# A change to a kernel

A Trainium2 kernel in raw Bass. Each change is traced through the code before it is run; then its result is given, and at the end why.

## The inputs

From the reference program:

~~~python
kernel_name = 'mk_macaron_d1_jaxref_r4_5ff95c'
~~~

The reference program's inputs, by name, type and shape:

~~~text
L0_attn_x: float32 [4, 2048, 256]
L0_attn_W_q: float32 [256, 256]
L0_attn_W_k: float32 [256, 256]
L0_attn_W_v: float32 [256, 256]
L0_attn_W_g: float32 [256, 256]
L0_attn_W_o: float32 [256, 256]
L0_attn_log_decay: float32 [256]
L0_ffn_norm_g: float32 [256]
L0_ffn_norm_b: float32 [256]
L0_ffn_slot_g: float32 [256]
L0_ffn_slot_b: float32 [256]
L0_ffn_scale: float32 [1]
L0_ffn_slot_embeds: float32 [16, 64, 256]
L0_ffn_Wg: float32 [16, 256, 512]
L0_ffn_bg: float32 [16, 512]
L0_ffn_Wu: float32 [16, 256, 512]
L0_ffn_bu: float32 [16, 512]
L0_ffn_Wd: float32 [16, 512, 256]
L0_ffn_bd: float32 [16, 256]
~~~

## The kernel

This version passes the check below. Parts that the changes do not touch are left out, as marked.

~~~python
from contextlib import ExitStack
import concourse.bass as bass
from concourse import mybir
F32 = mybir.dt.float32
F32R = mybir.dt.float32r
ALU = mybir.AluOpType
ACT = mybir.ActivationFunctionType
AX_X = mybir.AxisListType.X
P = 128
B, T, D = 4, 2048, 256
E, S, F = 16, 64, 512
CHUNK = 32
EPS = 1e-5
KD = D // P
KF = F // P
SL = E * S
NSC = SL // P
GT = 4
GN = GT * P
NG = T // GN
BANK = 512
HB = SL // BANK
DMA = 16
class Scope:
# ... lines 25 to 27 left out
    def sb(self, name, shape, dt=F32):
        return self.ctx.enter_context(self.nc.sbuf_tensor(self.tag + name, shape, dt))
    def ps(self, name, shape):
        return self.ctx.enter_context(self.nc.psum_tensor(self.tag + name, shape, F32))
    def sem(self, name):
        self.sems.append(self.nc.alloc_semaphore(self.tag + name))
        return self.sems[-1]
# ... lines 35 to 40 left out
def dve_wait(dve, c, sem, value):
    dve.wait_ge(sem, value)
    dve.memset(c["dve_carrier"][:, :], 0.0)
def pool_wait(pool, c, sem, value, col=0):
    pool.wait_ge(sem, value)
    pool.tensor_tensor(c["pool_carrier"][:, col:col + 1], c["minus_half"][:, 0:1], c["minus_half"][:, 0:1], ALU.add)
def setup_stage(nc, c, prm):
    with ExitStack() as ctx:
        al = Scope(nc, ctx, "su_")
# ... lines 50 to 56 left out
        loads, const_done, ident_zero = al.sem("loads"), al.sem("const_done"), al.sem("ident_zero")
        stats_done, mv_done, var_done = al.sem("stats_done"), al.sem("mv_done"), al.sem("var_done")
        rstd_done, emb_step, emb_done = al.sem("rstd_done"), al.sem("emb_step"), al.sem("emb_done")
        tr_done, hi_done, lo_done = al.sem("tr_done"), al.sem("hi_done"), al.sem("lo_done")
        bias_tr, bias_done = al.sem("bias_tr"), al.sem("bias_done")
# ... lines 62 to 82 left out
        def _(pool):
            pool.memset(c["ones"][:, :], 1.0).then_inc(const_done, 1)
            pool.memset(c["minus_half"][:, :], -0.5).then_inc(const_done, 1)
            pool.memset(c["ident"][:, :], 0.0).then_inc(ident_zero, 1)
            pool.wait_ge(ident_zero, 1)
            pool.affine_select(out=c["ident"][:, :], in_=c["ident"][:, :], compare_op=ALU.not_equal, fill=1.0,
                               base=0, pattern=[[-1, P]], channel_multiplier=1).then_inc(const_done, 1)
            pool.wait_ge(mv_done, NSC)
            pool.tensor_scalar(var_eps[:, :], mv[:, :, 1], 1.0, EPS, ALU.mult, ALU.add).then_inc(var_done, 1)
# ... lines 92 to 95 left out
        def _(dve):
# ... lines 97 to 111 left out
            dve.tensor_tensor(emb[:, :, :], emb[:, :, :], slot_b[:, :].unsqueeze(1).to_broadcast([P, NSC, D]),
                              ALU.add).then_inc(emb_step, 1)
# ... lines 114 to 121 left out
            dve.tensor_reduce(c["slot_shift"][:, :], shifted[:, :, :], AX_X, ALU.add).then_inc(emb_step, 1)
# ... lines 123 to 128 left out
        def _(pe):
            pe.wait_ge(const_done, 3)
            pe.wait_ge(emb_done, 1)
            for n in range(KD * HB):
# ... lines 133 to 135 left out
                for j in range(BANK // P):
                    mm = pe.transpose(tr[n % 2][:, j * P:(j + 1) * P], emb[:, h * (BANK // P) + j, k * P:(k + 1) * P],
                                      c["ident"][:, :])
                mm.then_inc(tr_done, 1)
            pe.wait_ge(lo_done, KD * HB)
            for i in range(2):
                mm = pe.transpose(tr[0][:, i * E * KF:(i + 1) * E * KF], bias_rows[:, i, :],
                                  c["ident"][0:E * KF, 0:E * KF])
            mm.then_inc(bias_tr, 1)
# ... lines 145 to 152 left out
def route_stage(nc, c, tag, x_in, slots, neg_row_max, logits_dram, xn_dram):
    with ExitStack() as ctx:
        al = Scope(nc, ctx, tag)
        lt = al.sb("lt", [P, NG, NSC, GN])
        et = al.sb("et", [P, NSC, GN])
        xin = [al.sb(f"xin{i}", [P, GT, D]) for i in range(2)]
        over_chunks = al.sb("over_chunks", [P, GN])
        xT_hi = [al.sb(f"xT_hi{i}", [P, KD, GN], F32R) for i in range(2)]
        xT_lo = [al.sb(f"xT_lo{i}", [P, KD, GN], F32R) for i in range(2)]
        xback = [al.sb(f"xback{i}", [P, GT, D]) for i in range(2)]
        xs_hi = [al.sb(f"xs_hi{i}", [P, D], F32R) for i in range(2)]
        xs_lo = [al.sb(f"xs_lo{i}", [P, D], F32R) for i in range(2)]
        e_hi = [al.sb(f"e_hi{i}", [P, SL], F32R) for i in range(2)]
# ... lines 166 to 169 left out
        gmax, neg_max = al.sb("gmax", [P, NSC, NG]), al.sb("neg_max", [P, NSC])
        gsum, tsum, inv = al.sb("gsum", [P, NSC, NG]), al.sb("tsum", [P, NSC]), al.sb("inv", [P, NSC])
        ps_l = [al.ps(f"ps_l{i}", [P, BANK]) for i in range(2)]
        ps_t = [al.ps(f"ps_t{i}", [P, BANK]) for i in range(HB)]
        ps_s = [al.ps(f"ps_s{i}", [P, BANK]) for i in range(KD * HB)]
        x_loaded = [al.sem(f"x_loaded{i}") for i in range(2)]
        xn_stored = [al.sem(f"xn_stored{i}") for i in range(2)]
        xback_loaded = [al.sem(f"xback_loaded{i}") for i in range(2)]
        lt_stored = [al.sem(f"lt_stored{g}") for g in range(NG)]
        stats_done, mv_done, var_done, rstd_done = (al.sem(n) for n in ("stats_done", "mv_done", "var_done", "rstd_done"))
        xn_done, chunk_max, row_tr, row_max_done = (al.sem(n) for n in ("xn_done", "chunk_max", "row_tr", "row_max_done"))
# ... lines 181 to 192 stand in the diff
                emit(b, True, True)
            emit(B - 1, True, True)
            emit(B, False, True)
        def exp_of(g, fill):
            return et if fill else lt[:, g, :, :]
        def exists(b, g, ahead):
            return not isinstance(b, int) or b * NG + g + ahead <= LAST
        @block.sync
        def _(sp):
# ... lines 202 to 218 left out
            def emit(b, fill, drain):
                for g in range(NG):
                    i = b * NG + g
                    par = (g + 1) % 2
                    if drain and (fill or g < NG - 1):
                        load_back(i, par)
                    if fill and not drain and g == NG - 1:
                        sp.wait_ge(xn_stored[0], DMA)
                        sp.dma_start(xback[0][:, :, :], xn_dram[0]).then_inc(xback_loaded[0], DMA)
                    if fill and exists(b, g, 3):
# ... lines 229 to 231 left out
                    if fill and exists(b, g, 2):
                        store_xn(i + 2, g % 2)
                    if fill:
                        sp.wait_ge(logit_out, NSC * (i + 1))
                        sp.dma_start(logits_dram[i], lt[:, g, :, :]).then_inc(lt_stored[g], DMA)
            batches(sp, emit)
            for s in lt_stored:
# ... lines 239 to 242 left out
        def _(pool):
            def norm_scale(i, par):
                pool_wait(pool, c, mv_done, GT * (i + 1))
                pool.tensor_scalar(var_eps[par][:, :], mv[par][:, :, 1], 1.0 + EPS, EPS * EPS,
                                   ALU.mult, ALU.add).then_inc(var_done, 1)
                pool.wait_ge(var_done, i + 1)
                pool.tensor_tensor(rstd[par][:, :], var_eps[par][:, :], c["minus_half"][:, 0:GT],
                                   ALU.pow).then_inc(rstd_done, 1)
            def normalize(i, par):
                pool_wait(pool, c, rstd_done, i + 1, 1)
                for t in range(GT):
                    last = pool.tensor_scalar(xin[par][:, t, :], xin[par][:, t, :], mv[par][:, t, 0:1],
                                              rstd[par][:, t:t + 1], ALU.subtract, ALU.mult)
                last.then_inc(xn_done, 1)
            norm_scale(0, 0)
# ... lines 258 to 266 stand in the diff
            for s in (xs_done, tsum_done, scaled, e_lo_done):
                dve.sem_inc(s, 1)
            def token_stats(i, par):
# ... lines 270 to 273 left out
                for t in range(GT):
                    dve.bn_aggr(mv[par][:, t, :], stats[par][:, t, :]).then_inc(mv_done, 1)
            def transposed_lo(i, par, k):
# ... lines 277 to 297 stand in the diff
                                  ALU.max, negate=True).then_inc(row_max_done, 1)
            def token_parts(j, par, t):
                dve.wait_ge(xs_hi_done, GT * j + t + 1)
                dve.tensor_tensor(xs_lo[t % 2][:, :], xback[par][:, t, :], rd(xs_hi[t % 2][:, :]),
                                  ALU.subtract).then_inc(xs_done, 1)
            def exp_lo(j, t, h):
                n = HB * (GT * j + t) + h
                dve.wait_ge(e_hi_done, n + 1)
                dve.tensor_tensor(e_lo[t % 2][:, h * BANK:(h + 1) * BANK], ps_t[h][:, :],
                                  rd(e_hi[t % 2][:, h * BANK:(h + 1) * BANK]), ALU.subtract).then_inc(e_lo_done, 1)
            def normalize(i):
                dve.wait_ge(rstd_done, i + 1)
                dve.wait_ge(mv_done, GT * (i + 1))
                for t in range(GT):
                    last = dve.tensor_scalar(xin[i][:, t, :], xin[i][:, t, :], mv[i][:, t, 0:1],
                                             rstd[i][:, t:t + 1], ALU.subtract, ALU.mult)
                last.then_inc(xn_done, 1)
            token_stats(0, 0)
            token_stats(1, 1)
            normalize(0)
            normalize(1)
            for k in range(KD):
                transposed_lo(0, 0, k)
            def emit(b, fill, drain):
# ... lines 322 to 350 stand in the diff
                        dve.tensor_reduce(tsum[:, :], gsum[:, :, :], AX_X, ALU.add).then_inc(tsum_done, 1)
                        dve.wait_ge(tsum_done, 1 + b)
                        dve.reciprocal(inv[:, :], tsum[:, :]).then_inc(inv_done, 1)
                        dve.wait_ge(inv_done, b)
                        dve.wait_ge(inv_mm, 1 + HB * (b - 1))
                        dve.tensor_tensor(diag[:, :, :], c["ident"][:, :].unsqueeze(1).to_broadcast([P, NSC, P]),
# ... lines 357 to 375 stand in the diff
                            dve.wait_ge(inv_out, 1 + HB * b)
                            for k in range(KD):
# ... lines 378 to 384 left out
        @block.scalar
        def _(act):
# ... lines 387 to 392 stand in the diff
                                   accum_out=gsum[:, sc, g:g + 1]).then_inc(exp_done, 1)
            act.sem_inc(inv_out, 1)
            for k in range(KD):
                transposed_hi(0, 0, k)
            def emit(b, fill, drain):
# ... lines 398 to 409 stand in the diff
                                act.wait_ge(xback_loaded[g % 2], DMA * (j // 2 + 1))
                            act.wait_ge(dispatched, 1 + GT * j + max(t - 1, 0))
                            act.activation(xs_hi[t % 2][:, :], xback[g % 2][:, t, :], ACT.Copy).then_inc(xs_hi_done, 1)
                            for h in range(HB):
# ... lines 414 to 419 stand in the diff
                                exponentials(g + 1, False, range(3 * t, min(3 * t + 3, NSC)))
                        if g == NG - 1:
                            act.wait_ge(scaled, 1 + KD * HB * (b - 1))
                            for h in range(HB):
                                act.wait_ge(inv_mm, 1 + HB * (b - 1) + h + 1)
# ... lines 425 to 437 stand in the diff
                                act.wait_ge(scaled, 1 + KD * HB * (b - 1) + HB * k + h + 1)
                                half = slots[:, k, h * (E // HB):(h + 1) * (E // HB), b - 1, :]
                                act.activation(half, half, ACT.Identity, bias=c["shift"][:, k:k + 1],
# ... lines 441 to 443 left out
        def _(pe):
            def transpose_tokens(i, par):
                pe.wait_ge(xn_done, i + 1)
                for k in range(KD):
                    for t in range(GT):
                        mm = pe.transpose(ps_t[k][:, t * P:(t + 1) * P], xin[par][:, t, k * P:(k + 1) * P],
                                          c["ident"][:, :])
                    mm.then_inc(xT_tr, 1)
            def logits(i, par, sc, start_of_phase):
                if sc == 0:
# ... lines 454 to 459 stand in the diff
                    pe.matmul(ps_l[sc % 2][:, :], c["emb_hi"][:, k, cols], xT_lo[par][:, k, :], start=False, stop=False)
                    mm = pe.matmul(ps_l[sc % 2][:, :], c["emb_lo"][:, k, cols], xT_hi[par][:, k, :],
                                   start=False, stop=k == KD - 1)
                mm.then_inc(logit_mm, 1)
            def transpose_row_max(i):
                pe.wait_ge(chunk_max, (NSC - 1) * (i + 1))
                for t in range(GT):
                    mm = pe.transpose(ps_t[0][:, t * P:(t + 1) * P], over_chunks[:, t * P:(t + 1) * P], c["ident"][:, :])
                mm.then_inc(row_tr, 1)
            def transpose_exp(j, g, t, fill):
                for h in range(HB):
                    for n in range(BANK // P):
                        mm = pe.transpose(ps_t[h][:, n * P:(n + 1) * P],
                                          exp_of(g, fill)[:, h * (BANK // P) + n, t * P:(t + 1) * P], c["ident"][:, :])
                    mm.then_inc(e_tr, 1)
            def dispatch(b, g, j, t):
# ... lines 476 to 481 left out
                for k in range(KD):
                    cols = slice(k * P, (k + 1) * P)
                    for h in range(HB):
                        half = slice(h * BANK, (h + 1) * BANK)
                        pe.matmul(ps_s[k * HB + h][:, :], xs_hi[t % 2][:, cols], e_hi[t % 2][:, half], start=start, stop=False)
                        pe.matmul(ps_s[k * HB + h][:, :], xs_hi[t % 2][:, cols], e_lo[t % 2][:, half], start=False, stop=False)
                    for h in range(HB):
                        half = slice(h * BANK, (h + 1) * BANK)
                        mm = pe.matmul(ps_s[k * HB + h][:, :], xs_lo[t % 2][:, cols], e_hi[t % 2][:, half],
                                       start=False, stop=stop)
                mm.then_inc(dispatched, 1)
# ... lines 493 to 495 left out
            def emit(b, fill, drain):
                for g in range(NG):
                    i = b * NG + g
                    j = i - NG
# ... lines 500 to 506 stand in the diff
                            pe.wait_ge(row_max_done, i)
                        if drain:
                            pe.wait_ge(e_lo_done, 1 + HB * GT * j)
# ... lines 510 to 516 stand in the diff
                        if nxt:
                            pe.wait_ge(xT_lo_done, KD * (i + 2))
                        else:
# ... lines 520 to 523 left out
                        transpose_exp(j, g, 0, fill)
                    mm(3)
                    mm(4)
                    for t in range(GT):
                        if drain:
                            pe.wait_ge(e_lo_done, 1 + HB * (GT * j + t + 1))
                            if t < GT - 1:
                                transpose_exp(j, g, t + 1, fill)
                            elif g == NG - 1:
                                pe.wait_ge(diag_done, b)
                                for h in range(HB):
                                    pe.matmul(ps_t[h][:, :], c["ones"][:, :],
                                              diag[:, h * (BANK // P):(h + 1) * (BANK // P), :],
                                              start=True, stop=True).then_inc(inv_mm, 1)
                            elif not fill:
                                pe.wait_ge(exp_done, NSC * (j + 2))
                                transpose_exp(j + 1, g + 1, 0, False)
# ... lines 541 to 547 stand in the diff
                            pe.wait_ge(inv_out, 1 + HB * b)
                        transpose_row_max(i)
            batches(pe, emit)
def expert_stage(nc, c, tag, prm, slots, eout):
    with ExitStack() as ctx:
        al = Scope(nc, ctx, tag)
# ... lines 554 to 568 left out
        gate_up_loaded = [al.sem(f"gate_up_loaded{q}") for q in range(2)]
        down_loaded = [al.sem(f"down_loaded{q}") for q in range(2)]
        bd_loaded = [al.sem(f"bd_loaded{q}") for q in range(2)]
        names = ("gate_up_hi", "gate_lo", "up_lo", "down_hi", "down_lo", "in_hi_done", "in_lo_done", "hidden_mm",
                 "gelu_done", "hidden_out", "h_hi_done", "h_lo_done", "down_mm", "eout_done")
        (gate_up_hi, gate_lo, up_lo, down_hi, down_lo, in_hi_done, in_lo_done, hidden_mm,
         gelu_done, hidden_out, h_hi_done, h_lo_done, down_mm, eout_done) = (al.sem(n) for n in names)
# ... lines 576 to 578 left out
        def pairs(eng, emit):
            emit(0, True)
            with eng.Fori(1, E // 2) as pair:
                emit(pair, False)
        @block.sync
        def _(sp):
# ... lines 585 to 589 left out
            def emit(pair, first):
                for q in range(2):
                    e = 2 * pair + q
# ... lines 593 to 599 left out
                    if not first:
                        load_bias(e - 2, q, isinstance(pair, int) and pair == 1)
            emit(0, True)
            emit(1, False)
            with sp.Fori(2, E // 2) as pair:
                emit(pair, False)
# ... lines 606 to 608 left out
        def _(pool):
            def emit(pair, first):
                for q in range(2):
                    e = 2 * pair + q
# ... lines 613 to 617 left out
                    pool_wait(pool, c, down_loaded[q], DMA * (pair + 1))
                    pool.tensor_scalar(hi["d"][q][:, :, :], raw["d"][q][:, :, :], 1.0, 0.0, ALU.mult, ALU.add).then_inc(down_hi, 1)
# ... lines 620 to 624 left out
        def _(act):
            def weights_hi(e, pair, q, first):
                act.wait_ge(gate_up_loaded[q], 2 * DMA * (pair + 1))
# ... lines 628 to 634 left out
            def emit(pair, first, last):
                for q in range(2):
                    e = 2 * pair + q
                    if not (last and q == 1):
                        weights_hi(e + 1, pair + q, 1 - q, first and q == 0)
                    for f in range(KF):
# ... lines 641 to 643 left out
                        act.activation(gel[q][:, f, :], ps_h[f][:, 0:R], ACT.Gelu,
                                       bias=c["biases"][:, bass.ds(e * KF + f, 1)]).then_inc(gelu_done, 1)
# ... lines 646 to 650 left out
            with act.Fori(1, E // 2 - 1) as pair:
                emit(pair, False, False)
            emit(E // 2 - 1, False, True)
        @block.vector
        def _(dve):
# ... lines 656 to 664 left out
            def rows_out(e, pair, q):
                dve.wait_ge(down_mm, e + 1)
                dve.wait_ge(bd_loaded[q], DMA * (pair + 1))
                for b in range(B):
                    half = slice((b % 2) * S, (b % 2) * S + S)
                    dve.tensor_tensor(eout[q * S:(q + 1) * S, b, pair, :], ps_o[q][half, (b // 2) * D:(b // 2 + 1) * D],
                                      bd[q][half, :], ALU.add).then_inc(eout_done, 1)
            dve.sem_inc(eout_done, 1)
            parts_lo(0, 0)
            def emit(pair, first, last):
                for q in range(2):
                    e = 2 * pair + q
                    if not (last and q == 1):
                        parts_lo(e + 1, 1 - q)
                    for f in range(KF):
                        dve.wait_ge(gelu_done, KF * e + f + 1)
                        dve.scalar_tensor_tensor(out=gel[q][:, f, :], in0=ps_h[f][:, R:2 * R],
                                                 scalar=c["biases"][:, bass.ds(E * KF + e * KF + f, 1)],
                                                 in1=gel[q][:, f, :], op0=ALU.add, op1=ALU.mult).then_inc(hidden_out, 1)
                    dve.wait_ge(h_hi_done, e + 1)
                    dve.tensor_tensor(h_lo[q][:, :, :], gel[q][:, :, :], rd(h_hi[q][:, :, :]), ALU.subtract).then_inc(h_lo_done, 1)
                    if not (first and q == 0):
                        rows_out(e - 1, pair - 1 + q, 1 - q)
            emit(0, True, False)
            with dve.Fori(1, E // 2 - 1) as pair:
                emit(pair, False, False)
# ... lines 691 to 693 left out
        def _(pe):
            def hidden(e, q, first):
# ... lines 696 to 698 left out
                for f in range(KF):
                    if not (first and q == 0):
                        pe.wait_ge(hidden_out, KF * (e - 1) + f + 1)
                    cols = slice(f * P, (f + 1) * P)
                    for i, n in enumerate("gu"):
                        out = ps_h[f][:, i * R:(i + 1) * R]
                        for k in range(KD):
                            pe.matmul(out, hi[n][q][:, k, cols], in_hi[q][:, k, :], start=k == 0, stop=False)
                            pe.matmul(out, hi[n][q][:, k, cols], in_lo[q][:, k, :], start=False, stop=False)
                            mm = pe.matmul(out, lo[n][q][:, k, cols], in_hi[q][:, k, :], start=False, stop=k == KD - 1)
                    mm.then_inc(hidden_mm, 1)
            def down(e, q, first):
# ... lines 711 to 714 left out
                for r in range(R // P):
                    out, rows = ps_o[q][:, r * D:(r + 1) * D], slice(r * P, (r + 1) * P)
                    for f in range(KF):
                        pe.matmul(out, h_hi[q][:, f, rows], hi["d"][q][:, f, :], start=f == 0, stop=False)
                        pe.matmul(out, h_hi[q][:, f, rows], lo["d"][q][:, f, :], start=False, stop=False)
                        mm = pe.matmul(out, h_lo[q][:, f, rows], hi["d"][q][:, f, :], start=False, stop=f == KF - 1)
                mm.then_inc(down_mm, 1)
# ... lines 722 to 724 left out
            with pe.Fori(1, E // 2) as pair:
                hidden(2 * pair, 0, False)
                down(2 * pair - 1, 1, False)
                hidden(2 * pair + 1, 1, False)
                down(2 * pair, 0, False)
            down(E - 1, 1, False)
def combine_stage(nc, c, tag, x_in, x_out, logits_dram, neg_row_max, eout):
    NT = T // P
    W = 2 * D + 2
    LO = D + 2
    BY_POOL = (1, 4, 6)
    BY_DVE = tuple(sc for sc in range(NSC) if sc not in BY_POOL)
    with ExitStack() as ctx:
        al = Scope(nc, ctx, tag)
        lt = [al.sb(f"lt{i}", [P, NSC, GN]) for i in range(2)]
        e_hi = [al.sb(f"e_hi{i}", [P, NSC, GN], F32R) for i in range(2)]
        e_lo = [al.sb(f"e_lo{i}", [P, NSC, GN], F32R) for i in range(2)]
# ... lines 742 to 748 left out
        lt_loaded = [[al.sem(f"lt_loaded{i}{h}") for h in range(2)] for i in range(2)]
        x_loaded = [al.sem(f"x_loaded{i}") for i in range(2)]
        stored = [al.sem(f"stored{i}") for i in range(2)]
        names = ("diag_done", "max_mm", "shifted", "exp_done", "hi_done", "lo_by_dve", "lo_by_pool",
                 "inv_done", "mixed", "finished", "twos_done", "eo_hi_done", "eo_lo_done")
        (diag_done, max_mm, shifted, exp_done, hi_done, lo_by_dve, lo_by_pool,
         inv_done, mixed, finished, twos_done, eo_hi_done, eo_lo_done) = (al.sem(n) for n in names)
# ... lines 756 to 762 left out
        def exists(b, g, ahead):
            return not isinstance(b, int) or b * NG + g + ahead <= LAST
# ... lines 765 to 767 left out
        def _(sp):
            x_g = x_in.rearrange("b (g p t) d -> (b g) p t d", g=NG, t=GT)
            y_g = x_out.rearrange("b (g p t) d -> (b g) p t d", g=NG, t=GT)
            def load_logits(n, par):
                for h in range(2):
                    half = slice(h * NSC // 2, (h + 1) * NSC // 2)
                    sp.dma_start(lt[par][:, half, :], logits_dram[n][:, half, :]).then_inc(lt_loaded[par][h], DMA)
# ... lines 775 to 783 left out
            def emit(b):
                for g in range(NG):
                    i = b * NG + g
                    if exists(b, g, 2):
                        sp.wait_ge(mixed, GT * i + 1)
                        load_logits(i + 2, g % 2)
                    if known(b, g) >= 1:
                        store(i - 1, (g + 1) % 2)
                        if exists(b, g, 1):
# ... lines 793 to 798 left out
        def _(pool):
            def max_diagonals(b, g, n):
                if n is not None and (not isinstance(n, int) or n > 0):
                    pool.wait_ge(max_mm, n)
                pool.tensor_tensor(diag[:, :, :], c["ident"][:, :].unsqueeze(1).to_broadcast([P, GT, P]),
# ... lines 804 to 830 left out
        def _(dve):
            def shift(n, par, sc):
# ... lines 833 to 836 left out
                dve.tensor_tensor(lt[par][:, sc, :], lt[par][:, sc, :], ps_r[par][:, :], ALU.add).then_inc(shifted, 1)
# ... lines 838 to 841 left out
            def finish(n, par, t, first):
# ... lines 843 to 849 left out
                dve.scalar_tensor_tensor(out=xout[par][:, t, :], in0=ps_y[t][:, 0:D], scalar=half_inv[t][:, :],
                                         in1=xin[par][:, t, :], op0=ALU.mult, op1=ALU.add).then_inc(finished, 1)
# ... lines 852 to 881 left out
        def _(act):
            def slot_out_hi(b, par, sc):
                act.activation(eo[:, par, sc, 0:D], eout[:, b, sc, :], ACT.Copy).then_inc(eo_hi_done, 1)
            def exponential(n, par, sc):
                act.wait_ge(shifted, NSC * n + sc + 1)
                act.activation(lt[par][:, sc, :], lt[par][:, sc, :], ACT.Exp).then_inc(exp_done, 1)
            def hi_part(n, par, sc, first):
                if sc == 0 and not first:
                    act.wait_ge(mixed, GT * (n - 1))
                act.wait_ge(exp_done, NSC * n + sc + 1)
                act.activation(e_hi[par][:, sc, :], lt[par][:, sc, :], ACT.Copy).then_inc(hi_done, 1)
# ... lines 893 to 913 left out
        def _(pe):
# ... lines 915 to 920 left out
            def mix(b, n, par, bpar, t, first):
# ... lines 922 to 924 left out
                for sc in range(NSC + 1):
# ... lines 926 to 938 left out
                    mm = pe.matmul(ps_y[t][:, 0:LO], e_lo[par][:, sc, tile], eo[:, bpar, sc, 0:LO],
                                   start=False, stop=sc == NSC - 1)
                mm.then_inc(mixed, 1)
# ... lines 942 to 954 left out
def attention_stage(nc, c, tag, prm, x_in, x_out):
    NGR = B * NG
    with ExitStack() as ctx:
        al = Scope(nc, ctx, tag)
# ... lines 959 to 972 left out
        sc = al.sb("sc", [P, GT, P])
# ... lines 974 to 977 left out
        ps_t, ps_q, ps_v, ps_g = ps[0:2], ps[2:4], ps[4:6], ps[6:8]
        def weights_block():
            with ExitStack() as wctx:
                wa = Scope(nc, wctx, tag + "w_")
                loaded, w_tr, hi_done, lo_done = (wa.sem(n) for n in ("loaded", "w_tr", "hi_done", "lo_done"))
                z_step, a_step, steps_done, mask_done = (wa.sem(n) for n in ("z_step", "a_step", "steps_done", "mask_done"))
# ... lines 984 to 1003 left out
                def _(act):
# ... lines 1005 to 1007 left out
                    act.activation(zcol[:, 3:4], zcol[:, 2:3], ACT.Ln, bias=c["ones"][:, 0:1]).then_inc(a_step, 1)
# ... lines 1009 to 1014 left out
                def _(dve):
# ... lines 1016 to 1018 left out
                    dve.scalar_tensor_tensor(out=zcol[:, 1:2], in0=zcol[:, 0:1], scalar=2.0, in1=ld[:, :],
                                             op0=ALU.mult, op1=ALU.add).then_inc(z_step, 1)
                    dve.wait_ge(a_step, 2)
                    dve.tensor_tensor(zcol[:, 5:6], zcol[:, 0:1], zcol[:, 3:4], ALU.add).then_inc(z_step, 1)
# ... lines 1023 to 1030 left out
                def _(pe):
                    pe.wait_ge(loaded, 6 * DMA)
                    for n, (w, k) in enumerate(jobs):
                        cols = slice(k * P, (k + 1) * P)
                        for j in range(KD):
                            if w == "m":
                                mm = pe.matmul(ps[n][:, 0:D], w_raw["q"][:, j, cols], w_raw["k"][:, j, :],
                                               start=j == 0, stop=j == KD - 1)
                            else:
                                mm = pe.transpose(ps[n][:, j * P:(j + 1) * P], w_raw[w][:, j, cols], c["ident"][:, :])
                        mm.then_inc(w_tr, 1)
        weights_block()
        x_loaded = [al.sem(f"x_loaded{i}") for i in range(2)]
        stored = [al.sem(f"stored{i}") for i in range(2)]
# ... lines 1045 to 1047 left out
        (stats_done, mv_done, var_done, rstd_done, xn_done, base_done, xT_tr, xT_hi_done,
         xT_lo_done, xT_out, q_mm, q_out, gate_mm, gate_done, v_mm, v_out,
         s_mm, s_masked, o_mm, o_gated, o_hi_done, o_lo_done, y_mm, y_done) = (al.sem(n) for n in names)
# ... lines 1051 to 1078 left out
        def _(pool):
            def norm_scale(g, q):
                pool_wait(pool, c, mv_done, GT * (g + 1))
                pool.tensor_scalar(var_eps[:, :], mv[q][:, :, 1], 1.0, EPS, ALU.mult, ALU.add).then_inc(var_done, 1)
                pool.wait_ge(var_done, g + 1)
                pool.tensor_tensor(rstd[q][:, :], var_eps[:, :], c["minus_half"][:, 0:GT], ALU.pow).then_inc(rstd_done, 1)
            def residual(g, q, first):
# ... lines 1086 to 1088 left out
                pool.tensor_tensor(base[q][:, :, :], xin[q][:, :, :], xn[q][:, :, :], ALU.add).then_inc(base_done, 1)
# ... lines 1090 to 1097 left out
        def _(dve):
# ... lines 1099 to 1105 left out
            def normalize(g, q, first):
                dve.wait_ge(rstd_done, g + 1)
                dve.wait_ge(mv_done, GT * (g + 1))
                if not first:
                    dve.wait_ge(xT_tr, KD * (g - 1))
                    dve.wait_ge(base_done, g - 1)
                for t in range(GT):
                    last = dve.tensor_scalar(xn[q][:, t, :], xin[q][:, t, :], mv[q][:, t, 0:1],
                                             rstd[q][:, t:t + 1], ALU.subtract, ALU.mult)
                last.then_inc(xn_done, 1)
# ... lines 1116 to 1133 left out
            def finish(g, q, first):
# ... lines 1135 to 1137 left out
                for h in range(KD):
                    dve.wait_ge(y_mm, KD * g + h + 1)
                    dve.tensor_tensor(xout[q][:, 2 * h:2 * h + 2, :], ps_t[h][:, :].rearrange("p (t d) -> p t d", d=D),
                                      base[q][:, 2 * h:2 * h + 2, :], ALU.add).then_inc(y_done, 1)
# ... lines 1142 to 1164 left out
        def _(act):
            def tokens_hi(g, q):
                for k in range(KD):
                    act.wait_ge(xT_tr, KD * g + k + 1)
                    act.activation(xT[q][:, k, :], ps_t[k][:, :], ACT.Copy).then_inc(xT_out, 1)
# ... lines 1170 to 1195 left out
        def _(pe):
# ... lines 1197 to 1200 left out
            def transpose_tokens(g, q):
                pe.wait_ge(xn_done, g + 1)
                for k in range(KD):
                    for t in range(GT):
                        mm = pe.transpose(ps_t[k][:, t * P:(t + 1) * P], xn[q][:, t, k * P:(k + 1) * P], c["ident"][:, :])
                    mm.then_inc(xT_tr, 1)
            def project(banks, w, q, done):
                for m in range(KD):
                    cols = slice(m * P, (m + 1) * P)
                    for k in range(KD):
                        mm = three(banks[m][:, :], w_hi[w][:, k, cols], w_lo[w][:, k, cols],
                                   xT_hi[q][:, k, :], xT_lo[q][:, k, :], k == 0, k == KD - 1)
                    mm.then_inc(done, 1)
            def rows(banks, a_hi, a_lo, w, done):
                for t in range(GT):
                    out = banks[t // 2][:, (t % 2) * D:(t % 2 + 1) * D]
                    for k in range(KD):
                        mm = three(out, a_hi[:, k, t * P:(t + 1) * P], a_lo[:, k, t * P:(t + 1) * P],
                                   w_hi[w][:, k, :], w_lo[w][:, k, :], k == 0, k == KD - 1)
                    if t % 2:
                        mm.then_inc(done, 1)
            def mix_values(g):
                pe.wait_ge(s_masked, g + 1)
                pe.wait_ge(v_out, KD * (g + 1))
                for k in range(KD):
                    cols = slice(k * P, (k + 1) * P)
                    for t in range(GT):
                        mm = pe.matmul(ps_v[k][:, t * P:(t + 1) * P], v[:, t, cols], sc[:, t, :], start=True, stop=True)
                    mm.then_inc(o_mm, 1)
            transpose_tokens(0, 0)
            def emit(g, q, before, ahead):
# ... lines 1232 to 1255 left out
                for t in range(GT):
                    cols = slice(t * P, (t + 1) * P)
                    for k in range(KD):
                        mm = pe.matmul(ps_g[0][:, cols], xT[q][:, k, cols], qT[:, k, cols],
                                       start=k == 0, stop=k == KD - 1)
                mm.then_inc(s_mm, 1)
# ... lines 1262 to 1266 left out
def feed_forward(nc, c, tag, prm, x_in, x_out, scratch):
    with ExitStack() as ctx:
        neg_row_max = ctx.enter_context(nc.sbuf_tensor(tag + "neg_row_max", [P, B, NG, GT], F32))
        with nc.sbuf_tensor(tag + "slots", [P, KD, E, B, S], F32) as slots:
# ... lines 1271 to 1276 left out
        al = Scope(nc, ctx, "")
        c = {n: al.sb(n, [P, w]) for n, w in (("ident", P), ("ones", P), ("minus_half", 8), ("dve_carrier", 1), ("pool_carrier", 2),
                                              ("gain", KD), ("shift", KD), ("slot_shift", NSC),
                                              ("biases", 2 * E * KF))}
# ... lines 1281 to 1309 left out
~~~

## The check

Each version is built for the chip and then run in the instruction-level simulator with its race detector on. The run must end, and the outputs must be finite and agree with the reference within bounds. A version can fail by a data race, a semaphore race, a deadlock, NaN or inf, wrong values, a read of memory that it has not written, or a refusal by the build. The simulator fills memory that was never written with NaN and refuses most reads of bytes that still belong to an earlier tile.

## Change 1, to the kernel above

~~~diff
--- before.py
+++ after.py
@@ -181,12 +181,14 @@
         scaled, slots_done = al.sem("scaled"), al.sem("slots_done")
         xT_tr, xT_hi_done, xT_lo_done = (al.sem(n) for n in ("xT_tr", "xT_hi_done", "xT_lo_done"))
         logit_mm, logit_out, max_done = (al.sem(n) for n in ("logit_mm", "logit_out", "max_done"))
+        slot_max = al.sem("slot_max")
         exp_done, e_tr, e_hi_done, e_lo_done = (al.sem(n) for n in ("exp_done", "e_tr", "e_hi_done", "e_lo_done"))
         xs_hi_done, xs_done, dispatched = (al.sem(n) for n in ("xs_hi_done", "xs_done", "dispatched"))
         tsum_done, inv_done, diag_done = (al.sem(n) for n in ("tsum_done", "inv_done", "diag_done"))
         inv_mm, inv_out = al.sem("inv_mm"), al.sem("inv_out")
         block = ctx.enter_context(nc.Block())
         LAST = B * NG - 1
+        HALF = NSC // 2
         def batches(eng, emit):
             emit(0, True, False)
             with eng.Fori(1, B - 1) as b:
@@ -258,9 +260,10 @@
             norm_scale(1, 1)
             def emit(b, fill, drain):
                 for g in range(NG):
+                    i = b * NG + g
                     if fill and exists(b, g, 2):
-                        norm_scale(b * NG + g + 2, g % 2)
-                        normalize(b * NG + g + 2, g % 2)
+                        norm_scale(i + 2, g % 2)
+                        normalize(i + 2, g % 2)
             batches(pool, emit)
         @block.vector
         def _(dve):
@@ -277,21 +280,26 @@
                 dve.wait_ge(xT_hi_done, KD * i + k + 1)
                 dve.tensor_tensor(xT_lo[par][:, k, :], ps_t[k][:, :], rd(xT_hi[par][:, k, :]),
                                   ALU.subtract).then_inc(xT_lo_done, 1)
-            def logits_out(b, g, i, sc, drain):
+            def over_chunks_max(g, i, sc):
                 dve.wait_ge(logit_mm, NSC * i + sc + 1)
-                if drain:
-                    dve.wait_ge(exp_done, NSC * (i - NG) + sc + 1)
-                    dve.wait_ge(lt_stored[g], DMA * b)
-                dve.tensor_scalar(lt[:, g, sc, :], ps_l[sc % 2][:, :], c["slot_shift"][:, sc:sc + 1], None, ALU.add,
-                                  ALU.max, accum_out=gmax[:, sc, g:g + 1]).then_inc(logit_out, 1)
-            def over_chunks_max(g, i, sc):
-                dve.wait_ge(logit_out, NSC * i + sc + 1)
                 if sc == 1:
                     dve.wait_ge(row_tr, 1 + i)
+                    dve.wait_ge(logit_out, NSC * i + 1)
                 else:
                     dve.wait_ge(chunk_max, (NSC - 1) * i + sc - 1)
-                dve.tensor_tensor(over_chunks[:, :], lt[:, g, 0, :] if sc == 1 else over_chunks[:, :], lt[:, g, sc, :],
-                                  ALU.max).then_inc(chunk_max, 1)
+                dve.scalar_tensor_tensor(out=over_chunks[:, :], in0=ps_l[sc % 2][:, :], scalar=c["slot_shift"][:, sc:sc + 1],
+                                         in1=lt[:, g, 0, :] if sc == 1 else over_chunks[:, :],
+                                         op0=ALU.add, op1=ALU.max).then_inc(chunk_max, 1)
+            def max_over_tokens(b, g, i, pair):
+                chunks = slice(2 * pair, 2 * pair + 2)
+                dve.wait_ge(logit_out, NSC * i + 2 * pair + 2)
+                dve.tensor_reduce(gmax[:, chunks, g], lt[:, g, chunks, :], AX_X, ALU.max).then_inc(slot_max, 1)
+            def negative_max(b, i, j, h, drain):
+                dve.wait_ge(slot_max, HALF * i + 2 * (h + 1))
+                if drain:
+                    dve.wait_ge(exp_done, NSC * (j + 1))
+                half = slice(h * HALF, (h + 1) * HALF)
+                dve.tensor_reduce(neg_max[:, half], gmax[:, half, :], AX_X, ALU.max, negate=True).then_inc(max_done, 1)
             def row_max(g, b, i):
                 dve.wait_ge(row_tr, 2 + i)
                 dve.tensor_reduce(neg_row_max[:, b, g, :], ps_t[0][:, :].rearrange("p (t s) -> p t s", s=P), AX_X,
@@ -322,29 +330,35 @@
                 for g in range(NG):
                     i = b * NG + g
                     j = i - NG
+                    def slot_maxima(pair):
+                        if fill:
+                            max_over_tokens(b, g, i, pair)
                     def out(sc):
-                        if fill:
-                            logits_out(b, g, i, sc, drain)
-                            if sc >= 2:
-                                over_chunks_max(g, i, sc - 1)
-                    nxt = fill and exists(b, g, 1)
+                        if fill and sc >= 1:
+                            over_chunks_max(g, i, sc)
                     nxt2 = fill and exists(b, g, 2)
                     def tile(t):
                         if drain:
                             exp_lo(j, t, 0)
                             exp_lo(j, t, 1)
                             token_parts(j, g % 2, t)
-                    out(0)
-                    if nxt:
-                        transposed_lo(i + 1, (g + 1) % 2, 0)
-                        transposed_lo(i + 1, (g + 1) % 2, 1)
-                    out(1)
+                    late = fill and not drain and g > 0
+                    if late:
+                        row_max(g - 1, b, i - 1)
+                        out(1)
+                    if fill and exists(b, g, 1):
+                        for k in range(KD):
+                            transposed_lo(i + 1, (g + 1) % 2, k)
+                    if not late:
+                        out(1)
                     out(2)
+                    slot_maxima(0)
                     if nxt2:
                         token_stats(i + 2, g % 2)
                     tile(0)
                     out(3)
                     out(4)
+                    slot_maxima(1)
                     tile(1)
                     if drain and g == NG - 1:
                         dve.wait_ge(exp_done, NSC * (j + 1))
@@ -357,19 +371,19 @@
                                           inv[:, :].unsqueeze(2).to_broadcast([P, NSC, P]),
                                           ALU.mult).then_inc(diag_done, 1)
                     out(5)
+                    if fill and g == NG - 1:
+                        negative_max(b, i, j, 0, drain)
                     tile(2)
                     out(6)
+                    slot_maxima(2)
                     tile(3)
                     out(7)
+                    slot_maxima(3)
                     if fill:
-                        over_chunks_max(g, i, NSC - 1)
                         if g == NG - 1:
-                            dve.wait_ge(logit_out, NSC * (i + 1))
-                            if drain:
-                                dve.wait_ge(exp_done, NSC * (j + 1))
-                            dve.tensor_reduce(neg_max[:, :], gmax[:, :, :], AX_X, ALU.max, negate=True)\
-                               .then_inc(max_done, 1)
-                        row_max(g, b, i)
+                            negative_max(b, i, j, 1, drain)
+                        if drain or g == NG - 1:
+                            row_max(g, b, i)
                     if drain:
                         if g == NG - 1:
                             dve.wait_ge(dispatched, 1 + GT * (j + 1))
@@ -387,6 +401,13 @@
             def transposed_hi(i, par, k):
                 act.wait_ge(xT_tr, KD * i + k + 1)
                 act.activation(xT_hi[par][:, k, :], ps_t[k][:, :], ACT.Copy).then_inc(xT_hi_done, 1)
+            def logits_out(b, g, i, sc, drain):
+                act.wait_ge(logit_mm, NSC * i + sc + 1)
+                if drain:
+                    act.wait_ge(exp_done, NSC * (i - NG) + sc + 1)
+                    act.wait_ge(lt_stored[g], DMA * b)
+                act.activation(lt[:, g, sc, :], ps_l[sc % 2][:, :], ACT.Identity,
+                               bias=c["slot_shift"][:, sc:sc + 1]).then_inc(logit_out, 1)
             def exponentials(g, fill, chunks):
                 for sc in chunks:
                     act.activation(exp_of(g, fill)[:, sc, :], lt[:, g, sc, :], ACT.Exp, bias=neg_max[:, sc:sc + 1],
@@ -398,12 +419,25 @@
                 for g in range(NG):
                     i = b * NG + g
                     j = i - NG
-                    if drain and fill and g > 0:
+                    steady = drain and fill
+                    if steady and g > 0:
                         act.wait_ge(e_tr, 1 + HB * GT * j)
-                        exponentials(g, True, range(NSC))
+                        exponentials(g, True, range(HALF))
+                        logits_out(b, g - 1, i - 1, NSC - 1, drain)
+                        exponentials(g, True, range(HALF, NSC))
+                    late = fill and not drain and g > 0
+                    if fill:
+                        logits_out(b, g, i, 0, drain)
+                        if late:
+                            logits_out(b, g, i, 1, drain)
                     if fill and exists(b, g, 1):
                         for k in range(KD):
                             transposed_hi(i + 1, (g + 1) % 2, k)
+                    if fill:
+                        if not late:
+                            logits_out(b, g, i, 1, drain)
+                        for sc in range(2, NSC) if not drain else (2,):
+                            logits_out(b, g, i, sc, drain)
                     if drain:
                         for t in range(GT):
                             if t == 0:
@@ -414,6 +448,9 @@
                                 act.wait_ge(e_tr, 1 + HB * (GT * j + t) + h + 1)
                                 act.activation(e_hi[t % 2][:, h * BANK:(h + 1) * BANK], ps_t[h][:, :],
                                                ACT.Copy).then_inc(e_hi_done, 1)
+                            if fill:
+                                for sc in ((3, 4), (5,), (6,), (7,) if g == NG - 1 else ())[t]:
+                                    logits_out(b, g, i, sc, drain)
                             if not fill and g < NG - 1:
                                 if t == 0:
                                     act.wait_ge(lt_stored[g + 1], DMA * B)
@@ -425,13 +462,14 @@
                                 act.activation(inv_rows[:, h * BANK:(h + 1) * BANK], ps_t[h][:, :],
                                                ACT.Copy).then_inc(inv_out, 1)
                     if fill and g == NG - 1:
-                        act.wait_ge(max_done, b + 1)
                         act.wait_ge(tsum_done, 1 + b)
                         act.wait_ge(e_tr, 1 + HB * GT * b * NG)
                         more = exists(b, g, 1)
                         if not more:
                             act.wait_ge(lt_stored[0], DMA * B)
-                        exponentials(0, more, range(NSC))
+                        for h in range(2):
+                            act.wait_ge(max_done, 2 * b + h + 1)
+                            exponentials(0, more, range(h * HALF, (h + 1) * HALF))
                     if drain and g == NG - 1:
                         for k in range(KD):
                             for h in range(HB):
@@ -454,6 +492,8 @@
                     pe.wait_ge(xT_lo_done, KD * (i + 1))
                 if not (start_of_phase and sc < 2):
                     pe.wait_ge(logit_out, NSC * i + sc - 1)
+                if sc >= 3 or (sc < 2 and not start_of_phase):
+                    pe.wait_ge(chunk_max, (NSC - 1) * i + (sc - 2 if sc >= 3 else sc - 1))
                 cols = slice(sc * P, (sc + 1) * P)
                 for k in range(KD):
                     pe.matmul(ps_l[sc % 2][:, :], c["emb_hi"][:, k, cols], xT_hi[par][:, k, :], start=k == 0, stop=False)
@@ -500,7 +540,11 @@
                     begin = isinstance(b, int) and b == 0 and g == 0
                     mm = (lambda sc: logits(i, g % 2, sc, begin)) if fill else (lambda sc: None)
                     nxt = fill and exists(b, g, 1)
+                    late = fill and not drain and g > 0
                     mm(0)
+                    if late:
+                        transpose_row_max(i - 1)
+                        mm(1)
                     if nxt:
                         pe.wait_ge(xT_lo_done, KD * (i + 1))
                         if not begin:
@@ -510,7 +554,8 @@
                             if g == 0:
                                 pe.wait_ge(inv_out, 1 + HB * (b - 1))
                         transpose_tokens(i + 1, (g + 1) % 2)
-                    mm(1)
+                    if not late:
+                        mm(1)
                     mm(2)
                     if drain and (fill or g == 0):
                         pe.wait_ge(exp_done, NSC * (j + 1))
@@ -541,7 +586,7 @@
                             dispatch(b, g, j, t)
                         if t < NSC - 5:
                             mm(5 + t)
-                    if fill:
+                    if fill and (drain or g == NG - 1):
                         if nxt:
                             pe.wait_ge(xT_lo_done, KD * (i + 2))
                         if drain and g == NG - 1:
~~~

### Trace

1. Hunks in order.
- Semaphore `slot_max` and constant `HALF` = 4 are added.
- Pool: `i` is named; same calls.
- DVE helpers: `logits_out` leaves DVE. `over_chunks_max` reads `ps_l` through `scalar_tensor_tensor`. `max_over_tokens` fills `gmax` per chunk pair. `negative_max` writes half of `neg_max` per `max_done`.
- DVE `emit`: new order, with `late` (b=0, g>0) and a deferred `row_max`.
- ACT: gains `logits_out` (writes `lt`, increments `logit_out`), split exponentials, chunk 7 deferred.
- - PE: a `chunk_max` wait in `logits`, an early `transpose_row_max(i - 1)` when `late`, a final one when `drain or g == NG - 1`.

2. Values. NSC=8, NG=4, GT=4, HB=2, KD=2. `logit_out` gains 8 per group, all from ACT; `chunk_max` 7, all from DVE; `slot_max` 4, which equals `HALF`; `max_done` now 2 per batch. The only printed `max_done` wait is `2 * b + h + 1`, giving 1,2 at b=0, 3,4 at b=1 and 7,8 at b=3. Each counter has one incrementing engine, so no threshold can be met by a different engine's increment.

3. Can PE overwrite a `ps_l` bank that still has a reader? Chunk k of group i finishes its DVE read at `chunk_max` = 7i+k. For sc=3, PE waits for `7i + 1`, chunk 1, same bank 1. For sc=7 it is 7i+5. For sc=0 of the next group it is 7i-1, chunk 6 of the previous group; for sc=1 it is 7i, chunk 7. sc=2 has no new wait, because its bank last held chunk 0, which DVE takes from `lt[:, g, 0, :]`. ACT's read of the same chunk is covered by `NSC * i + sc - 1`. Both readers are covered.

4. Do ACT and DVE read the same `ps_l` bank together? Both wait only on `logit_mm` for sc≥1, so the two reads may overlap. The Trainium skill's PSUM page states that two engines in one bank × quadrant collide on silicon, ScalarE read with VectorE read included. The check names a PSUM bank conflict under data races. Two reads change no bytes, however, and an access-order detector has nothing to order between them. Whether this simulator reports read against read is not settled by the printed lines. This stays a real risk.

5. Operands. The new `scalar_tensor_tensor` has one PSUM tensor, one SBUF tensor and a `[P, 1]` SBUF scalar, all from partition 0. One PSUM input is the limit, so it is legal. Its output is SBUF. ACT Identity reads PSUM and writes SBUF fp32 with an SBUF bias. `gmax[:, chunks, g]` is [P,2], matching the reduce of [P,2,512] over X. `neg_max[:, half]` is [P,4] from [P,4,4]. `slot_shift` comes from the setup stage. The conditional in the ACT `for sc in` header and the indexed tuple of tuples parse and give integers.

6. `lt` accesses. DVE at sc=1 waits `NSC * i + 1`, so chunk 0 is written. `max_over_tokens` waits 8i+2p+2, so both chunks of the pair are written. SP stores after 8(i+1). ACT rewrites in the next batch after `exp_done` 8(i-4)+sc+1 and `lt_stored[g]` = 16b. Is ACT ordered after DVE's earlier reads? Those exponentials came after a `max_done` wait; that reduction waited on `slot_max`, and the earlier groups' reads precede it. ACT reading its own `lt` writes is closed by the same chain: `logit_out` → `slot_max` → `max_done`.

7. `gmax` and `neg_max`. The h=0 reduction waits `slot_max` 4i+2, covering chunks 0..3; h=1 waits 4i+4. With drain both wait `exp_done` 8(j+1) at g=3, so all exponentials of the old batch have read `neg_max`. ACT reads half h only after its own `max_done`.

8. First batch by hand. PE g=0: mm(0), transposes of group 1, mm(1), mm(2) at `logit_out` 1, mm(3) at 2 and `chunk_max` 1. ACT: chunk 0, `transposed_hi`, chunk 1, chunks 2..7. DVE: `transposed_lo`, out(1), out(2), and the pairs. These agree. PE g=1: mm(0) waits `xT_lo_done` 4, `logit_out` 7 and `chunk_max` 6. `transpose_row_max(0)` needs `chunk_max` 7, and the `xT_lo_done` 4 just met frees `ps_t[0]`. Then mm(1) waits 8 and 7. DVE does `row_max(0)` and out(1), with `row_tr` threshold 2; ACT does chunks 0 and 1 before `transposed_hi(2)`. PE's `row_max_done` wait of 1 is met before it transposes tokens. Groups 2 and 3 repeat, and group 3 also closes its own row maximum on PE and DVE. Each group gets exactly one.

9. The initial value of `row_tr` is in left-out lines; the thresholds `1 + i` and `2 + i` existed before and keep their meaning.

10. Steady batch, b=1, g=1 (i=5, j=1). ACT waits `e_tr` 9, the last transpose of j=0, which PE issues at t=2 of group 4 after DVE tile(2). ACT then does exponentials 0..3, chunk 7 of group 4, and exponentials 4..7. DVE's `slot_maxima(3)` in group 4 waits for that chunk 7; does ACT wait on anything DVE issues after it? `e_tr` 9 needs only tile(2), issued earlier. Chunk 7 needs `logit_mm` 40, issued by PE at t=2. No cycle.

11. PE then needs `row_max_done` 5 before transposing tokens. DVE `row_max` follows `slot_maxima(3)`, already released, and PE's final `transpose_row_max(4)` needs `chunk_max` 35, which needs no `logit_out` of chunk 7. PE mm(0) of group 5 needs only `logit_out` 39. ACT's chunk 0 needs that mm. Free again.

12. Tile loop. mm(4) needs `logit_out` 8i+3 from chunk 2, done by ACT before t=0. DVE `slot_maxima(1)` needs chunk 3, supplied after ACT's t=0, whose `e_hi` depends on transposes PE issued before mm(3). mm(5) needs chunk 3 and `chunk_max` 7i+3, the latter from out(3). mm(6) needs chunk 4, also after t=0. mm(7) needs chunk 5, supplied after t=1. DVE `slot_maxima(2)` needs chunk 5, likewise supplied. No wait points backwards.

13. g=3 with drain. ACT emits chunk 7 after t=3, before its `inv_mm` wait. PE's `diag_done` comes from DVE after tile(1), before out(5). ACT's exponentials of group 0 wait on `max_done`; DVE's second half comes after out(7) and `slot_maxima(3)`, both supplied. PE's row-maximum transpose waits `inv_out`, which ACT issues before those exponentials. No cycle.

14. SP waits `logit_out` 8(i+1), now later on ACT. ACT's next `xback_loaded` comes from `load_back(i, par)`, issued before this SP wait, and ACT's chunk 7 precedes that need. Closed. At b=3 the in-place exponentials wait `lt_stored[0]`, which SP reached in group 12. At b=4 nothing fills, and the order is the old one.

15. Values: the maxima are the same numbers as before, and ACT Identity is a scale-and-add in fp32, so agreement should hold.

16. Weighing: every byte conflict found has an ordering wait and the engine orders are acyclic. The riskiest new access is DVE's read of `ps_l[sc % 2]` against PE's next write, closed by the added `pe.wait_ge(chunk_max, ...)`. What remains is the unordered ACT/DVE read pair of step 4, which would be a bank conflict if reads alone are reported. A pass is forecast.

Verdict before the run: it passes the check (chance of passing: 77 in 100).

### Result

The version failed with a data race.

~~~text
PsumBankConflict: PSUM bank conflict (core 0): DVE READ(f1r_ps_l1) and the earlier Activation READ(f1r_ps_l1) both use PSUM bank 1, partitions 0-31, and nothing orders them: the earlier instruction is Activation instruction #11 and engine DVE is only synchronized with Activation instructions through #10.
Prior Instruction I-1989 : ACT Activation wait:S[f1r_logit_mm]>=2 out=[dt.float32@f1r_lt_set+512:[[16384, 128], [1, 512]]] in=[dt.float32@f1r_ps_l1_set:[[512, 128], [1, 512]], dt.float32@slot_shift_set+1:[[8, 128], [1, 1]], 1, 0] func=ActivationFunctionType.Identity  update:S[f1r_logit_out]++1
Current Instruction I-684 : DVE TensorScalarPtr wait:S[f1r_logit_out]>=1 out=[dt.float32@f1r_over_chunks_set:[[512, 128], [1, 512]]] in=[dt.float32@f1r_ps_l1_set:[[512, 128], [1, 512]], dt.float32@slot_shift_set+1:[[8, 128], [1, 1]], dt.float32@f1r_lt_set:[[16384, 128], [1, 512]]] op0=AluOpType.add reverse0=False op1=AluOpType.max reverse1=False apply_transpose=False is_tensor_scalar_addr=False is_scalar_tensor_tensor=True is_tensor_tensor_scan=False negate_second_output=False  update:S[f1r_chunk_max]++1
~~~

## Trying a fix

Step 4 found this fault: Activation I-1989 (`logit_mm` >= 2) and DVE I-684 (`logit_out` >= 1) both read chunk 1 in `ps_l1`. DVE covers Activation only through #10, not #11. The repair makes every `over_chunks_max` wait for ACT's own chunk, `NSC * i + sc + 1`.

~~~diff
--- before.py
+++ after.py
@@ -285,7 +285,7 @@
                 if sc == 1:
                     dve.wait_ge(row_tr, 1 + i)
-                    dve.wait_ge(logit_out, NSC * i + 1)
                 else:
                     dve.wait_ge(chunk_max, (NSC - 1) * i + sc - 1)
+                dve.wait_ge(logit_out, NSC * i + sc + 1)
                 dve.scalar_tensor_tensor(out=over_chunks[:, :], in0=ps_l[sc % 2][:, :], scalar=c["slot_shift"][:, sc:sc + 1],
                                          in1=lt[:, g, 0, :] if sc == 1 else over_chunks[:, :],
~~~

Both reads of every chunk become ordered, and PE's `chunk_max` wait orders the next use of the bank. The new risk is deadlock: PE's final `transpose_row_max` now needs ACT's deferred chunk 7. ACT reaches it after `e_tr` increments and `logit_mm` that PE issued by t=2, so no cycle appears. Chunks 3 to 6 follow ACT tiles already needed by DVE. Another hidden conflict remains possible; a pass is favoured. Chance of passing: 85 in 100.

The patched version passed the check.

The run confirms the added order and shows no deadlock; the patched version was not run on a chip. The patch cures the fault and keeps both readers. It gives up the overlap of the two reads, and with it step 11's point that PE's `transpose_row_max(4)` needs no chunk 7 on ACT. The forecast's "Both reads of every chunk" is too wide: chunk 0 has one reader of `ps_l`, ACT.

## Why change 1 failed

The deciding rule is in the Trainium skill's PSUM page: two engines must not use one bank × quadrant together, reads against reads included. Before the change DVE alone read `ps_l`; it took the running maximum from `lt`, so no second reader existed.

A chip can be harmed wherever the two reads overlap: the page measured ScalarE-read with VectorE-read raising `PSUM_COLLISION` on 20 of 20 executes, with mostly wrong data when such reads overlap.

The trace in hindsight. Step 4 found the exact pair and kept it as a risk, but argued against a report: "Two reads change no bytes, however, and an access-order detector has nothing to order between them." That argument takes a bank conflict to need a write. The step's "Both wait only on `logit_mm` for sc≥1" is also false: DVE waits for `row_tr` and `logit_out` at `NSC * i + 1` when `sc` is 1 and for `chunk_max` after that, and ACT waits for `exp_done` and `lt_stored[g]` under `drain`. None of these waits orders the two reads of one chunk. The same step had cited the PSUM page, which includes reads against reads, and that made the pair a fault of the kernel before the run. The step's sentence "The check names a PSUM bank conflict under data races" has no support in the printed check, which names a data race but no bank conflict; the result shows that the detector reports the conflict as one.

Step 3's "Both readers are covered" holds only against PE's next write; it never tests the readers against each other. Step 16 narrowed the question to "every byte conflict found has an ordering wait" and named DVE's read against PE's next write as the riskiest new access, although the unordered pair was already in hand. Step 11's "needs only `logit_out` 39" leaves out two waits of the same `mm(0)`, `xT_lo_done` 12 and `chunk_max` 34; this has no part in the failure. The wait counts that steps 2, 3, 8 and 10 to 12 give agree with the failing version. The patched version still has two readers of `ps_l`, now in a fixed order for each chunk that both read.

To carry over. When a change moves one consumer of a PSUM bank to another engine, check every pair of engines on that bank × quadrant, read against read too. Two readers of one bank × quadrant on different engines that are released by the same matmul count need an order between them.
